# A change to a kernel

A Trainium2 kernel in raw Bass. Each change is traced through the code before it is run; then its result is given, and at the end why.

## The inputs

The reference program's inputs, by name, type and shape:

~~~text
L0_attn_x: float32 [16, 256, 128]
L0_attn_wq: float32 [16, 64, 128]
L0_attn_wk: float32 [16, 64, 128]
L0_attn_wv: float32 [16, 64, 128]
L0_attn_wo: float32 [128, 1024]
L0_ffn_w1: float32 [8, 128, 64]
L0_ffn_b1: float32 [8, 64]
L0_ffn_w2: float32 [8, 64, 128]
L0_ffn_b2: float32 [8, 128]
L0_ffn_centroids: float32 [8, 128]
L0_ffn_w_route: float32 [8, 128]
L1_attn_in_proj_w: float32 [644, 128]
L1_attn_out_proj_w: float32 [128, 256]
L1_attn_A_log: float32 [4]
L1_attn_dt_bias: float32 [4]
L1_attn_Dparam: float32 [4]
L1_attn_ln_w: float32 [256]
L1_attn_ln_b: float32 [256]
L1_attn_ni_w: float32 [128]
L1_attn_ni_b: float32 [128]
L1_attn_no_w: float32 [128]
L1_attn_no_b: float32 [128]
L1_ffn_Wqkv: float32 [6, 128, 3072]
L1_ffn_q_scale: float32 [6, 64]
L1_ffn_k_scale: float32 [6, 64]
L1_ffn_Wo: float32 [6, 1024, 128]
L1_ffn_ln_g: float32 [6, 128]
L1_ffn_ln_b: float32 [6, 128]
L1_ffn_W1: float32 [6, 128, 682]
L1_ffn_b1: float32 [6, 682]
L1_ffn_W2: float32 [6, 341, 128]
L1_ffn_b2: float32 [6, 128]
~~~

## The kernel

This version passes the check below. Parts that the changes do not touch are left out, as marked.

~~~python
from contextlib import ExitStack
import numpy as np
import concourse.bass as bass
from concourse import mybir
F32 = mybir.dt.float32
BF16 = mybir.dt.bfloat16
I32 = mybir.dt.int32
ALU = mybir.AluOpType
ACT = mybir.ActivationFunctionType
AX = mybir.AxisListType
P = 128
D = 128
NB = 16
S = 256
T = S // P
H = 16
DH = 64
INNER = H * DH
HALF = 8
NE = 8
DE = 64
EH = NE * DE
DEPTH = 6
WINDOW = 32
FI = int(D * 4 * 2 / 3)
FC = [(0, 128), (128, 128), (256, FI - 256)]
SH = 4
DI = SH * 64
NS = 64
EPS = 1e-5
LN_CAP = float(np.log(0.99))
GUARD = 95.0
STEPS = 16
MASKED = -1e30
CAUSAL = [(0, 128), (0, 256)]
LOCAL = [(0, 128), (96, 160)]
def program(nc, a, out):
    ctx = ExitStack()
    with ctx:
        def sb(name, shape, dt=F32):
            return ctx.enter_context(nc.sbuf_tensor(name, shape, dt))
        def sem(name):
            return ctx.enter_context(nc.semaphore(name))
        bank = {n: ctx.enter_context(nc.psum_tensor(n, [P, 512], F32))
# ... lines 45 to 57 left out
        ones = sb("ones", [P, P])
        rot = sb("rot", [P, 4, T, DH])
        w_big = sb("w_big", [P, 3 * INNER])
        w_o = sb("w_o", [P, 8, D])
        w_moe1 = sb("w_moe1", [P, EH])
# ... lines 63 to 73 left out
        neg_a = sb("neg_a", [P, SH])
        qk_scale = sb("qk_scale", [P, DEPTH, 2, DH])
        ln_gb = sb("ln_gb", [P, DEPTH, 2])
        w_f1 = sb("w_f1", [P, 2 * FI])
        w_f2 = sb("w_f2", [P, 3, D])
        b_f1 = sb("b_f1", [P, DEPTH, 6])
        b_f2 = sb("b_f2", [P, DEPTH, D])
        tabs = sb("tabs", [P, 4, T, DH])
        cur = sb("cur", [P, T, D])
        mid = sb("mid", [P, T, D])
# ... lines 84 to 88 left out
        kt = sb("kt", [P, H // 2, S])
        v = sb("v", [P, T, INNER])
        sq = sb("sq", [P, 2, 512])
        rq = sb("rq", [P, 8, 512])
# ... lines 93 to 98 left out
        rinv = sb("rinv", [P, T, H])
        o = sb("o", [P, T, INNER])
        ot = sb("ot", [P, 8, S])
        hid = sb("hid", [P, 3, S])
# ... lines 103 to 112 left out
        xsh = sb("xsh", [P, S])
        vs, xshs = [v, sb("v_odd", [P, T, INNER])], [xsh, sb("xsh_odd", [P, S])]
        def flat(b):
            return b[:, :, :].rearrange("p t n -> p (t n)")
# ... lines 117 to 129 left out
            c_sq.append(flat_sq[:, 0:1024].rearrange("p (t h n) -> p t h n", t=T, h=SH))
            c_bcd.append(flat_sq[:, 1024:1024 + T * 132].rearrange("p (t n) -> p t n", t=T))
            c_dec.append(flat_dec[:, 0:1536].rearrange("p (h n) -> p h n", h=SH))
            c_gm.append(flat_gm[:, 0:1536].rearrange("p (h n) -> p h n", h=SH))
        c_bt = v2[0:NS, 1536:1792]
        c_ct = v2[0:NS, 1792:2048]
        c_lb = rq2[:, 0:1024].rearrange("p (g n) -> p g n", g=8)
        c_arg = rq2[:, 1024:2048].rearrange("p (g n) -> p g n", g=8)
        c_g = rq2[:, 2048:2432]
        c_yt = rq2[:, 2560:3072].rearrange("p (c n) -> p c n", c=2)
        st_b, mv_b, sm_b = sb("st_b", [P, T, 6]), sb("mv_b", [P, T, 2]), sb("sm_b", [P, T, 2])
        dts = sb("dts", [P, 10, 8])
        dec_all = [sb("dec_even", [P, 2 * SH]), sb("dec_odd", [P, 2 * SH])]
        gmx = sb("gmx", [P, T, 12])
        flag = sb("flag", [P, 2])
        flag1 = sb("flag1", [1, 2])
        eps_c = sb("eps_c", [P, 4])
        xsf = sb("xsf", [P, S])
        carrier = sb("carrier", [P, 2])
        e_bc = vs[1][:, :, :].rearrange("p t n -> p (t n)").rearrange("p (s n) -> p s n", s=STEPS)
        e_dec = sb("e_dec", [P, STEPS, 2])
        e_x = sb("e_x", [P, 2, STEPS])
        e_y = sb("e_y", [P, 2, STEPS])
        e_h = sb("e_h", [P, 2, NS])
        e_t = sb("e_t", [P, NS])
        d_bcd = nc.dram_tensor("scratch_bcd", (S, 132), F32).ap()
        d_dec = nc.dram_tensor("scratch_dec", (S, SH), F32).ap()
        d_x = nc.dram_tensor("scratch_x", (S, DI), F32).ap()
        d_y = nc.dram_tensor("scratch_y", (S, DI), F32).ap()
        first_in, consts_in, w2_in, xrest_in = sem("first_in"), sem("consts_in"), sem("w2_in"), sem("xrest_in")
        qk_in, v_in, o_in, f_in = sem("qk_in"), sem("v_in"), sem("o_in"), sem("f_in")
        out_done = sem("out_done")
        tabs_done = sem("tabs_done")
        prep, prep_t, prep_ok = sem("prep"), sem("prep_t"), sem("prep_ok")
        slow = sem("slow")
        x_final = sem("x_final")
        def signals(prefix, names):
            return {n: sem(prefix + n) for n in names.split()}
        core = "scores max_done exp_done pt_tr pt_done pv_done o_done o_tr ot_done wo_done state_done "
        A = signals("a_", core + "mean_done xnorm_done xn_done tr_x xt_done xt_now qkt_done qk_done qk_moved tr_v v_done "
                    "route_ps sumsq_in sumsq gate_in gate_exp lg_done gate_tr gatet_done moe_h moe_gelu moe_gated moe_tr "
                    "moet_done link_p link_a alink_p")
        C = signals("c_", "mean0 rstd0 mean1 rstd1 mean2 rstd2 mean3 rstd3 xn_done tr_x xt_done zx bcd bct zx_out bcd_out "
                    "bct_out sq_out dt_in dt_exp soft lb_done cums lrow arg_done dec1 dec_done g_ps gm_done guard_ps "
                    "gmx_done flag_tr flag_out scan_ok y_ps y_out yn_done yn_tr yt_done o_ps x_done link_f link_b alink_f alink_b")
        B = signals("b_", core + "cur_in tr_x xt_done proj sq_done ssq_done ssum_done raw_done r_done rot_cos rot_sin rot_sum rot_done "
                    "qkt_ready qkt_done v_ps v_done mid_done mid_kept mid_tr midt_done back_tr back_out mean rstd xn2_done xn2_tr xt2_done "
                    "hid_ps hid_out hid_gelu hid_done f_done link_a link_n link_f alink_p alink_7 alink_f")
        prep_a, slow_dma, prob_clear = sem("prep_a"), sem("slow_dma"), sem("prob_clear")
        block = ctx.enter_context(nc.Block())
        def W2_LOADS():
            yield triu[:, :], a["triu"]
            yield later[:, :], a["later"]
            yield rot[:, :, :, :], a["rot"].rearrange("k (t p) e -> p k t e", p=P)
            yield w_in[:, :], a["w_in"]
            yield w_out[:, :, :], a["w_out"].rearrange("(c p) n -> p c n", p=P)
            yield ni[:, 0:1], a["ni_w"].rearrange("(p a) -> p a", a=1)
            yield ni[:, 1:2], a["ni_b"].rearrange("(p a) -> p a", a=1)
            yield lnw[:, :, 0], a["ln_w"].rearrange("(c p) -> p c", p=P)
            yield lnw[:, :, 1], a["ln_b"].rearrange("(c p) -> p c", p=P)
            yield now[:, 0, :], a["no_w"].rearrange("(a n) -> a n", a=1).broadcast_to((P, D))
            yield now[:, 1, :], a["no_b"].rearrange("(a n) -> a n", a=1).broadcast_to((P, D))
            for n, k in enumerate(("A_log", "dt_bias", "Dparam")):
                yield hp[:, n, :], a[k].rearrange("(a n) -> a n", a=1).broadcast_to((P, SH))
            for n, k in enumerate(("q_scale", "k_scale")):
                yield qk_scale[:, :, n, :], a[k].rearrange("(a l) e -> a l e", a=1).broadcast_to((P, DEPTH, DH))
            yield ln_gb[:, :, 0], a["f_g"]
            yield ln_gb[:, :, 1], a["f_b"]
            for c in range(6):
                f0, fn = FC[c % 3]
                f0 += FI * (c // 3)
                yield b_f1[0:fn, :, c], a["b_f1"][f0:f0 + fn, :]
            yield b_f2[:, :, :], a["b_f2"].rearrange("(a l) n -> a l n", a=1).broadcast_to((P, DEPTH, D))
        N_W2 = len(list(W2_LOADS()))
        N_CONST, N_FIRST = 6, 5
        N_TABS = T * 2 + T * 2 * 2
        def exact_scan(pool, par):
            with nc.allow_non_contiguous_dma("rare path"):
                def moved(ins):
                    ins.then_inc(slow_dma, 16)
                    pool.wait_ge(slow_dma, 16)
                    pool.dma_reset(range(slow_dma.num, slow_dma.num + 1))
                    pool.sem_clear(slow_dma)
                def did(ins):
                    ins.then_inc(slow, 1)
                    pool.wait_ge(slow, 1)
                    pool.sem_clear(slow)
                for t in range(T):
                    moved(pool.dma_start(d_bcd[P * t:P * t + P, :], c_bcd[par][:, t, :]))
                    moved(pool.dma_start(d_dec[P * t:P * t + P, :], dec_all[par][:, SH * t:SH * t + SH]))
                    moved(pool.dma_start(d_x[P * t:P * t + P, :], c_x[par][:, t, :]))
                did(pool.memset(e_h[:, :, :], 0.0))
                with pool.Fori(0, S // STEPS) as n:
                    at = n * STEPS
                    for i in range(STEPS):
                        moved(pool.dma_start(e_bc[:, i:i + 1, :],
                                             d_bcd[bass.ds(at + i, 1), 0:2 * NS].unsqueeze(0).broadcast_to((P, 1, 2 * NS))))
                    for hh in range(2):
                        for e in range(2):
                            h = 2 * hh + e
                            moved(pool.dma_start(e_dec[64 * e:64 * e + 64, :, hh],
                                                 d_dec[bass.ds(at, STEPS), h].unsqueeze(0).broadcast_to((64, STEPS))))
                        moved(pool.dma_start(e_x[:, hh, :], d_x[bass.ds(at, STEPS), P * hh:P * hh + P].rearrange("s p -> p s")))
                    for i in range(STEPS):
                        for hh in range(2):
                            hs = e_h[:, hh, :]
                            did(pool.tensor_scalar(e_t[:, :], e_bc[:, i, 0:NS], e_x[:, hh, i:i + 1], None, ALU.mult))
                            did(pool.tensor_scalar(hs, hs, e_dec[:, i, hh:hh + 1], None, ALU.mult))
                            did(pool.tensor_tensor(hs, hs, e_t[:, :], ALU.add))
                            did(pool.tensor_scalar(hs, hs, -10.0, 10.0, ALU.max, ALU.min))
                            did(pool.tensor_tensor(e_t[:, :], hs, e_bc[:, i, NS:2 * NS], ALU.mult))
                            w = NS // 2
                            while w >= 1:
                                dst = e_t[:, 0:w] if w > 1 else e_y[:, hh, i:i + 1]
                                did(pool.tensor_tensor(dst, e_t[:, 0:w], e_t[:, w:2 * w], ALU.add))
                                w //= 2
                    for hh in range(2):
                        moved(pool.dma_start(d_y[bass.ds(at, STEPS), P * hh:P * hh + P].rearrange("s p -> p s"), e_y[:, hh, :]))
                for t in range(T):
                    moved(pool.dma_start(c_y[:, t, :], d_y[P * t:P * t + P, :]))
        def wait(eng, s, n):
            if not isinstance(n, int) or n > 0:
                eng.wait_ge(s, n)
        def chain(eng, s, it, per):
            n = [0]
            def link(ins):
                n[0] += 1
                ins.then_inc(s, 1)
                eng.wait_ge(s, it * per + n[0])
                return ins
            link.n, link.sem, link.it = n, s, it
            link.per = per
            return link
        def tile_cols(span):
            return [(0, span[0][1]), (span[0][1], span[0][1] + span[1][1])]
        def pe_scores(pe, G, u, h, span, mask, q_t, k_t):
            cols = tile_cols(span)
            b = DH * (h % 2)
            wait(pe, G["exp_done"], after(u * H, h - 1))
            pe.matmul(sc[h % 2][:, 0:cols[1][1]], ident_bf[:, :], mask[:, :], start=True, stop=False)
            for t in range(T):
                k0, kn = span[t]
                m = pe.matmul(sc[h % 2][:, cols[t][0]:cols[t][1]], q_t[b:b + DH, h // 2, P * t:P * t + P],
                              k_t[b:b + DH, h // 2, k0:k0 + kn], start=False, stop=(t == T - 1))
            m.then_inc(G["scores"], 1)
        def pe_turn(pe, G, u, h, span):
            pe.wait_ge(G["exp_done"], u * H + h + 1)
            wait(pe, G["pt_done"], after(u * H, h - 1))
            q = prob[:, h % 2, :]
            pe.transpose(tp[h % 2][:, 0:128], q[:, 0:128], ident[:, :])
            pe.transpose(tp[h % 2][:, 128:256], q[:, 384:512], ident[:, :])
            if span is LOCAL:
                m = pe.transpose(tp[h % 2][:, 256:256 + WINDOW], q[0:WINDOW, 256:384], ident[0:WINDOW, 0:WINDOW])
            else:
                m = pe.transpose(tp[h % 2][:, 256:384], q[:, 256:384], ident[:, :])
            m.then_inc(G["pt_tr"], 1)
        def pe_weigh(pe, G, u, h, vals):
            pe.wait_ge(G["pt_done"], u * H + h + 1)
            if h % HALF == 0:
                wait(pe, G["o_done"], u * 2 + h // HALF)
            q = pt[:, h % 2, :]
            c = DH * (h % HALF)
            vv = [vals[:, t, h * DH:h * DH + DH] for t in range(T)]
            pe.matmul(ov[0][:, c:c + DH], q[:, 0:128], vv[0], start=True, stop=True)
            pe.matmul(ov[1][:, c:c + DH], q[:, 128:256], vv[1], start=True, stop=False)
            pe.matmul(ov[1][:, c:c + DH], q[:, 256:384], vv[0], start=False, stop=True).then_inc(G["pv_done"], 1)
        def dve_top(dve, G, u, h, span):
            cols = tile_cols(span)
            dve.wait_ge(G["scores"], u * H + h + 1)
            for t in range(T):
                m = dve.tensor_reduce(nm[:, h, t:t + 1], sc[h % 2][:, cols[t][0]:cols[t][1]], AX.X, ALU.max, negate=True)
            m.then_inc(G["max_done"], 1)
        def act_exp(act, G, u, h, span):
            cols = tile_cols(span)
            act.wait_ge(G["max_done"], u * H + h + 1)
            wait(act, G["pt_tr"], after(u * H, h - 1))
            for t in range(T):
                n = span[t][1]
                at = [0, 512 - n][t]
                m = act.activation(prob[:, h % 2, at:at + n], sc[h % 2][:, cols[t][0]:cols[t][1]], ACT.Exp,
                                   bias=nm[:, h, t:t + 1], accum_out=rs[:, t, h:h + 1])
            m.then_inc(G["exp_done"], 1)
        def after(heads, n):
            return heads + n if not isinstance(heads, int) else max(heads + n, 0)
        def pe_heads(pe, G, u, span, mask, extra):
            pe_scores(pe, G, u, 0, span, mask, qt, kt)
            pe_scores(pe, G, u, 1, span, mask, qt, kt)
            for h in range(H):
                pe_turn(pe, G, u, h, span)
                if h + 2 < H:
                    pe_scores(pe, G, u, h + 2, span, mask, qt, kt)
                if h > 0:
                    pe_weigh(pe, G, u, h - 1, v)
                extra(h)
            pe_weigh(pe, G, u, H - 1, v)
        def pe_turn_out(pe, G, u):
            for g in range(4):
                t, hf = g // 2, g % 2
                if g == 0:
                    pe.wait_ge(G["o_done"], u * 2 + 2)
                    pe.wait_ge(G["pt_done"], u * H + H)
                if g >= 2:
                    pe.wait_ge(G["ot_done"], u * 4 + g - 1)
                for j in range(4):
                    m = pe.transpose(tp[g % 2][:, 128 * j:128 * j + 128],
                                     o[:, t, 512 * hf + 128 * j:512 * hf + 128 * j + 128], ident[:, :])
                m.then_inc(G["o_tr"], 1)
        def on_dve(h):
            return h % 4 != 3
        def pt_copy(eng, G, u, h, span, copy):
            n = 256 + (WINDOW if span is LOCAL else P)
            eng.wait_ge(G["pt_tr"], u * H + h + 1)
            wait(eng, G["pv_done"], after(u * H, h - 1))
            wait(eng, G["pt_done"], u * H + h)
            copy(pt[:, h % 2, 0:n], tp[h % 2][:, 0:n]).then_inc(G["pt_done"], 1)
        def dve_heads(dve, G, u, span, link, extra):
            dve_top(dve, G, u, 0, span)
            dve_top(dve, G, u, 1, span)
            for h in range(H):
                if on_dve(h):
                    pt_copy(dve, G, u, h, span, dve.tensor_copy)
                if h + 2 < H:
                    dve_top(dve, G, u, h + 2, span)
                if h == HALF:
                    dve_norm(dve, G, u, 0, link)
                extra(h)
        def dve_norm(dve, G, u, hf, link):
            dve.wait_ge(G["pv_done"], u * H + HALF * (hf + 1))
            link(dve.reciprocal(rinv[:, :, HALF * hf:HALF * hf + HALF], rs[:, :, HALF * hf:HALF * hf + HALF]))
            for t in range(T):
                m = dve.tensor_tensor(
                    o[:, t, 512 * hf:512 * hf + 512].rearrange("p (h e) -> p h e", h=HALF),
                    ov[t][:, :].rearrange("p (h e) -> p h e", h=HALF),
                    rinv[:, t, HALF * hf:HALF * hf + HALF].unsqueeze(2).broadcast_to((P, HALF, DH)), ALU.mult)
            m.then_inc(G["o_done"], 1)
        def out_copy(eng, G, u, g, copy):
            eng.wait_ge(G["o_tr"], u * 4 + g + 1)
            wait(eng, G["ot_done"], u * 4 + g)
            t, hf = g // 2, g % 2
            copy(ot[:, 4 * hf:4 * hf + 4, P * t:P * t + P],
                 tp[g % 2][:, :].rearrange("p (c n) -> p c n", c=4)).then_inc(G["ot_done"], 1)
        def act_heads(act, G, u, span, extra):
            act_exp(act, G, u, 0, span)
            act_exp(act, G, u, 1, span)
            for h in range(H):
                if not on_dve(h):
                    pt_copy(act, G, u, h, span, lambda o_, i_: act.activation(o_, i_, ACT.Copy))
                if h + 2 < H:
                    act_exp(act, G, u, h + 2, span)
                extra(h)
        def stats(dve, link, src, s, m_v):
            dve.bn_stats(s, src).then_inc(link.sem, 1)
            link.n[0] += 1
            dve.wait_ge(link.sem, link.it * link.per + link.n[0])
            dve.tensor_copy(carrier[:, 0:1], eps_c[:, 0:1])
            return dve.bn_aggr(m_v, s)
        def rstd(act, link, m_v, r):
            link(act.activation(r[:, 1:2], m_v[:, 1:2], ACT.Ln, bias=eps_c[:, 0:1]))
            return act.activation(r[:, 0:1], r[:, 1:2], ACT.Exp, scale=-0.5)
        def a_stages(i):
            known = isinstance(i, int)
            return (not known or i < NB), (not known or i > 0)
        A_PAIR = [5, 6, 7, 8, 9, 10, 11, 12]
        def a_pe(pe, i):
            new, old = a_stages(i)
            u = i - 1
            if old:
                pe.wait_ge(A["xt_now"], u + 1)
                wait(pe, A["state_done"], u)
                for g in range(4):
                    t, c = g // 2, g % 2
# ... lines 401 to 460 left out
        def a_dve(dve, i):
# ... lines 462 to 541 left out
            dve.tensor_tensor(xs, xs, ov[0][:, 0:T * D].rearrange("p (t n) -> p t n", t=T), ALU.add
                              ).then_inc(A["state_done"], 1)
            assert link.n[0] == link.per, link.n
        def a_act(act, i):
# ... lines 546 to 593 left out
        def c_stages(i):
            known = isinstance(i, int)
            return not known or i < NB, not known or i > 0
# ... lines 597 to 673 left out
        def c_dve(dve, i, par):
# ... lines 675 to 710 left out
            if front:
# ... lines 712 to 715 left out
                dve.tensor_tensor(dts[:, 0, :].rearrange("p (t h) -> p t h", t=T), c_bcd[par][:, :, 128:132],
                                  hp[:, 1, :].unsqueeze(1).broadcast_to((P, T, SH)), ALU.add).then_inc(C["dt_in"], 1)
            if back:
                dve.wait_ge(C["flag_tr"], k + 1)
# ... lines 720 to 729 left out
            if front:
# ... lines 731 to 746 left out
                dve.wait_ge(C["soft"], i + 1)
                dve.tensor_copy(c_lb[:, :, :], d[8].unsqueeze(2).broadcast_to((P, 8, P))).then_inc(C["lb_done"], 1)
            if back:
                for t in range(T):
# ... lines 751 to 786 left out
        N_LINK_F, N_LINK_B = 22, 16
        def c_act(act, i, par):
# ... lines 789 to 792 left out
            if front:
# ... lines 794 to 811 left out
                for t in range(T):
                    act.wait_ge(C["bcd_out"], i * T + T)
                    act.activation(c_sq[par][:, t, :, 64:128], c_bcd[par][:, t, 0:NS].unsqueeze(1).broadcast_to((P, SH, NS)),
                                   ACT.Square).then_inc(C["sq_out"], 1)
            if back:
# ... lines 817 to 840 left out
        def c_pool(pool, k, par):
            pool.wait_ge(C["flag_out"], k + 1)
            pool.wait_ge(C["y_out"], k * T + T)
            pool.wait_ge(C["dec1"], k + 1)
            pool.tensor_tensor(carrier[:, 1:2], eps_c[:, 0:1], eps_c[:, 0:1], ALU.add)
            bound = pool.value_load(flag1[0:1, 0:1].bitcast(I32))
            with pool.If(bound > int(np.float32(GUARD).view(np.int32))):
                exact_scan(pool, par)
            pool.memset(flag1[0:1, 1:2], 0.0).then_inc(C["scan_ok"], 1)
        NU = DEPTH * NB
        GROUPS = [(t, k, hf) for hf in range(2) for t in range(T) for k in range(2)]
        QK_SLOT = {2 * g: g for g in range(8)}
        V_SLOT = {1: 0, 5: 1, 7: 2, 9: 3}
        TURN_SLOT = {5: 0, 7: 1, 9: 2, 11: 3, 13: 4, 15: 5}
        def b_stages(i):
            known = isinstance(i, int)
            return [not known or 0 <= i - n < NU for n in (-1, 0, 1, 2, 3)]
        def layer_of(n):
            return n // NB
        def read_out(pe, *uses):
            for there, s, n in uses:
                if there:
                    return wait(pe, s, n)
        def b_pe(pe, i, par):
# ... lines 865 to 868 left out
            def turn_qk(n, g):
                pe.wait_ge(B["rot_done"], n * 8 + g + 1)
                for j in range(4):
                    m = pe.transpose(pj[0][:, P * j:P * j + P], rq[:, g, P * j:P * j + P], ident[:, :])
                m.then_inc(B["qkt_ready"], 1)
            def turn_out(n, g, bank):
                hf, t = g // 2, g % 2
                pe.wait_ge(B["o_done"], n * 2 + hf + 1)
                for j in range(4):
                    m = pe.transpose(bank[:, P * j:P * j + P], o[:, t, 512 * hf + P * j:512 * hf + P * j + P], ident[:, :])
                m.then_inc(B["o_tr"], 1)
            def hidden(n, c, bank):
                f0, fn = FC[c]
                for a_ in range(2):
                    m = pe.matmul(bank[0:fn, S * a_:S * a_ + S], w_f1[:, FI * a_ + f0:FI * a_ + f0 + fn], xt2[:, :],
                                  start=True, stop=True)
                m.then_inc(B["hid_ps"], 1)
            def bank0(h):
# ... lines 887 to 898 left out
                if h == 4:
# ... lines 900 to 908 left out
                    if ffn:
                        pe.wait_ge(ot_out, w * 4 + 4)
                        pe.wait_ge(o_in, 16 * (layer_of(w) + 1))
                        for t in range(T):
                            for c in range(8):
# ... lines 914 to 916 left out
                if h in TURN_SLOT and new:
                    g = TURN_SLOT[h]
                    if g == 0:
                        read_out(pe, (att and not ffn, qk_out, u * 8 + 8), (ffn, B["mid_done"], w + 1))
                        if last:
                            pe.wait_ge(B["state_done"], z + 1)
                    else:
                        between = {1: (ffn, B["midt_done"], w + 1), 2: (ffn, B["back_out"], w + 1),
                                   3: (att, ot_out, u * 4 + 1), 4: (ffn, B["xt2_done"], w + 1),
# ... lines 926 to 928 left out
                if h == 6 and ffn:
                    read_out(pe, (new, qk_out, i * 8 + 1), (last, B["state_done"], z + 1))
                    pe.wait_ge(B["mid_done"], w + 1)
                    for t in range(T):
                        m = pe.transpose(pj[0][:, P * t:P * t + P], mid[:, t, :], ident[:, :])
                    m.then_inc(B["mid_tr"], 1)
                if h == 8 and ffn:
                    read_out(pe, (new, qk_out, i * 8 + 2))
                    pe.wait_ge(B["midt_done"], w + 1)
                    for t in range(T):
                        m = pe.transpose(pj[0][:, P * t:P * t + P], xsf[:, P * t:P * t + P], ident[:, :])
                    m.then_inc(B["back_tr"], 1)
                if h == 10 and att:
                    read_out(pe, (new, qk_out, i * 8 + 3), (ffn, B["back_out"], w + 1))
                    turn_out(u, 0, pj[0])
                if h == 12 and ffn:
                    read_out(pe, (new, qk_out, i * 8 + 4), (att, ot_out, u * 4 + 1))
                    pe.wait_ge(B["xn2_done"], w * T + T)
                    for t in range(T):
                        m = pe.transpose(pj[0][:, P * t:P * t + P], xn2[:, t, :], ident[:, :])
                    m.then_inc(B["xn2_tr"], 1)
                if h == 14 and nxt:
                    read_out(pe, (new, qk_out, i * 8 + 5))
                    pe.wait_ge(B["cur_in"], i + 2)
                    for t in range(T):
                        m = pe.transpose(pj[0][:, P * t:P * t + P], cur[:, t, :], ident[:, :])
                    m.then_inc(B["tr_x"], 1)
            def bank1(h):
                if h in QK_SLOT and new:
                    g = QK_SLOT[h]
                    if g == 0:
                        pe.wait_ge(B["xt_done"], i + 1)
                        pe.wait_ge(qk_in, 16 * (layer_of(i) + 1))
                    before = {0: ((last, hid_out, z * 3 + 2), (att, raw_out, u * 8 + 8)),
                              1: ((True, v_out, i * 4 + 1),),
                              2: ((ffn, ot_out, w * 4 + 4), (True, raw_out, i * 8 + 2)),
                              3: ((True, v_out, i * 4 + 2),),
                              4: ((True, v_out, i * 4 + 3),),
                              5: ((True, v_out, i * 4 + 4),),
                              6: ((att, ot_out, u * 4 + 2), (True, raw_out, i * 8 + 6)),
                              7: ((ffn, hid_out, w * 3 + 1), (True, raw_out, i * 8 + 7))}[g]
                    read_out(pe, *before)
                    t, k, hf = GROUPS[g]
                    c = INNER * k + 512 * hf
                    pe.matmul(pj[1][:, :], xshs[par][:, P * t:P * t + P], w_big[:, c:c + 512], start=True, stop=True
                              ).then_inc(B["proj"], 1)
                if h in V_SLOT and new:
                    g = V_SLOT[h]
                    if g == 0:
                        pe.wait_ge(v_in, 16 * (layer_of(i) + 1))
                    pe.wait_ge(raw_out, i * 8 + h // 2 + 1)
                    t, c = g // 2, g % 2
                    pe.matmul(pj[1][:, :], xshs[par][:, P * t:P * t + P],
                              w_big[:, 2 * INNER + 512 * c:2 * INNER + 512 * c + 512], start=True, stop=True
                              ).then_inc(B["v_ps"], 1)
                if h == 3 and ffn:
                    read_out(pe, (new, raw_out, i * 8 + 2), (last, hid_out, z * 3 + 2))
                    turn_out(w, 3, pj[1])
                if h == 11 and att:
                    read_out(pe, (new, raw_out, i * 8 + 6), (ffn, ot_out, w * 4 + 4))
                    turn_out(u, 1, pj[1])
                if h == 13 and ffn:
                    read_out(pe, (new, raw_out, i * 8 + 7), (att, ot_out, u * 4 + 2))
                    pe.wait_ge(B["xt2_done"], w + 1)
                    pe.wait_ge(f_in, 16 * 4 * (layer_of(w) + 1))
                    hidden(w, 0, pj[1])
                if h == 15 and ffn:
                    read_out(pe, (new, raw_out, i * 8 + 8), (True, hid_out, w * 3 + 1))
                    hidden(w, 1, pj[1])
            def weigh(h):
                if h == 0 and ffn:
                    pe_weigh(pe, B, w, H - 1, vs[par])
                if h > 0 and att:
                    if h == 1:
                        pe.wait_ge(v_out, u * 4 + 4)
                    pe_weigh(pe, B, u, h - 1, vs[1 - par])
            for h in range(H):
# ... lines 1006 to 1015 left out
                late = h in (1, 9)
                if not late:
                    weigh(h)
                bank1(h)
# ... lines 1020 to 1022 left out
        def shifted(dve, dst, src, done):
            dve.tensor_copy(dst[0:64, :], src[0:64, 0:S])
            dve.tensor_copy(dst[64:128, 1:S], src[64:128, 0:S - 1]).then_inc(done, 1)
        def turned(eng, n, par, g, copy):
            t, k, hf = GROUPS[g]
            eng.wait_ge(B["qkt_ready"], n * 8 + g + 1)
            wait(eng, B["qkt_done"], n * 8 + g)
            copy((kts if k else qts)[par][:, 4 * hf:4 * hf + 4, P * t:P * t + P],
                 pj[0][:, :].rearrange("p (c n) -> p c n", c=4)).then_inc(B["qkt_done"], 1)
        def raw_copy(eng, n, g, copy):
            eng.wait_ge(B["proj"], n * 8 + g + 1)
            wait(eng, B["rot_cos"], after(n * 8, g - 1))
            wait(eng, B["rot_sin"], after(n * 8, g - 1))
            copy(raw[:, g % 2, :], pj[1][:, :]).then_inc(B["raw_done"], 1)
        def turned_out(eng, n, g, bank, copy):
            hf, t = g // 2, g % 2
            eng.wait_ge(B["o_tr"], n * 4 + g + 1)
            wait(eng, B["ot_done"], n * 4 + g)
            copy(ot[:, 4 * hf:4 * hf + 4, P * t:P * t + P], bank[:, :].rearrange("p (c n) -> p c n", c=4)
                 ).then_inc(B["ot_done"], 1)
        def b_dve(dve, i, par):
# ... lines 1044 to 1048 left out
            def squares(n, g):
                if not isinstance(n, int) or n > 0:
                    dve.wait_ge(B["rot_done"], n * 8 + g - 7)
                dve.wait_ge(B["sq_done"], n * 8 + g + 1)
                dve.tensor_reduce(ss[:, g, :], sq[:, g % 2, :].rearrange("p (h e) -> p h e", h=HALF), AX.X, ALU.add
                                  ).then_inc(B["ssq_done"], 1)
                dve.wait_ge(B["ssq_done"], n * 8 + g + 1)
                dve.tensor_scalar(ss[:, g, :], ss[:, g, :], 1e-24, None, ALU.max).then_inc(B["ssum_done"], 1)
            def cos_part(n, g):
                t, k, hf = GROUPS[g]
                dve.wait_ge(B["raw_done"], n * 8 + g + 1)
                if g == 0:
                    dve.wait_ge(tabs_done, (layer_of(n) + 1) * N_TABS)
                if not isinstance(n, int) or n > 0:
                    dve.wait_ge(B["qkt_ready"], n * 8 + g - 7)
                dve.tensor_tensor(rq[:, g, :].rearrange("p (h e) -> p h e", h=HALF),
                                  raw[:, g % 2, :].rearrange("p (h e) -> p h e", h=HALF),
                                  tabs[:, 2 * k, t, :].unsqueeze(1).broadcast_to((P, HALF, DH)), ALU.mult
                                  ).then_inc(B["rot_cos"], 1)
            def copy_out(h):
# ... lines 1069 to 1076 left out
                if h == 5 and ffn:
                    dve.wait_ge(B["wo_done"], w + 1)
                    if last:
                        dve.wait_ge(B["mid_kept"], z + 1)
                    dve.tensor_tensor(mid[:, :, :], y[:, bass.ds((w % NB) * T, T), :],
                                      pj[0][:, 0:2 * D].rearrange("p (t n) -> p t n", t=T), ALU.add
                                      ).then_inc(B["mid_done"], 1)
                if h == 5 and last:
                    dve.wait_ge(B["f_done"], z + 1)
                    if not ffn:
                        dve.wait_ge(B["mid_kept"], z + 1)
                    ys = y[:, bass.ds((z % NB) * T, T), :]
                    dve.tensor_tensor(ys, ys, pj[0][:, S:S + 2 * D].rearrange("p (t n) -> p t n", t=T), ALU.add
                                      ).then_inc(B["state_done"], 1)
                if h == 7 and ffn:
                    dve.wait_ge(B["mid_tr"], w + 1)
# ... lines 1093 to 1100 left out
                if h == 13 and ffn:
                    dve.wait_ge(B["xn2_tr"], w + 1)
                    gb = ln_gb[:, bass.ds(layer_of(w), 1), :].rearrange("p a n -> p (a n)")
                    dve.tensor_scalar(xt2[:, :], pj[0][:, 0:S], gb[:, 0:1], gb[:, 1:2],
                                      ALU.mult, ALU.add).then_inc(B["xt2_done"], 1)
# ... lines 1106 to 1143 left out
        def b_act(act, i, par):
# ... lines 1145 to 1150 left out
            def factor(n, g, link):
                act.wait_ge(B["ssum_done"], n * 8 + g + 1)
                link(act.activation(ss[:, g, :], ss[:, g, :], ACT.Ln, scale=2.0 ** 20))
                act.activation(ss[:, g, :], ss[:, g, :], ACT.Exp, scale=-0.5, bias=eps_c[:, 1:2]).then_inc(B["r_done"], 1)
            def hidden_out(n, c, bank):
                fn = FC[c][1]
                act.wait_ge(B["hid_ps"], n * 3 + c + 1)
                copy(hsb[0:fn, c, :], bank[0:fn, :]).then_inc(B["hid_out"], 1)
# ... lines 1159 to 1180 left out
            def extra(h):
# ... lines 1182 to 1194 left out
                if h == 1 and last:
                    act.preload_act_table_set("gelu_and_others")
                    fb = b_f1[:, bass.ds(layer_of(z), 1), :].rearrange("p a n -> p (a n)")
                    act.wait_ge(B["hid_out"], z * 3 + 3)
                    for c, (f0, fn) in enumerate(FC):
# ... lines 1200 to 1206 left out
            for h in range(H):
                copy_out(h)
                if att and not on_dve(h):
                    pt_copy(act, B, u, h, LOCAL, copy)
                if h + 2 < H and att:
# ... lines 1212 to 1215 left out
        def b_cur(pool, n, first_layer=False):
            if not first_layer:
                pool.wait_ge(B["state_done"], n - NB + 1)
            wait(pool, B["tr_x"], n)
            pool.tensor_copy(cur[:, :, :], y[:, bass.ds((n % NB) * T, T), :]).then_inc(B["cur_in"], 1)
        def b_keep(pool, n):
            pool.wait_ge(B["mid_done"], n + 1)
            pool.tensor_tensor(y[:, bass.ds((n % NB) * T, T), :], mid[:, :, :],
                               b_f2[:, bass.ds(layer_of(n), 1), :].broadcast_to((P, T, D)), ALU.add).then_inc(B["mid_kept"], 1)
        def b_rotate(pool, i, groups):
            for g in groups:
                t, k, hf = GROUPS[g]
                src = raw[:, g % 2, :].rearrange("p (h e) -> p h e", h=HALF)
                dst = rb[:, g % 2, :].rearrange("p (h e) -> p h e", h=HALF)
                if g == 0:
                    pool.wait_ge(tabs_done, (layer_of(i) + 1) * N_TABS)
                pool.wait_ge(B["raw_done"], i * 8 + g + 1)
                for lo in (0, 32):
                    m = pool.tensor_tensor(dst[:, :, lo:lo + 32], src[:, :, 32 - lo:64 - lo],
                                           tabs[:, 2 * k + 1, t, lo:lo + 32].unsqueeze(1).broadcast_to((P, HALF, 32)), ALU.mult)
                m.then_inc(B["rot_sin"], 1)
                pool.wait_ge(B["rot_sin"], i * 8 + g + 1)
                pool.wait_ge(B["rot_cos"], i * 8 + g + 1)
                pool.tensor_tensor(rq[:, g, :], rq[:, g, :], rb[:, g % 2, :], ALU.add).then_inc(B["rot_sum"], 1)
                pool.wait_ge(B["rot_sum"], i * 8 + g + 1)
                pool.wait_ge(B["r_done"], i * 8 + g + 1)
                q = rq[:, g, :].rearrange("p (h e) -> p h e", h=HALF)
                pool.tensor_tensor(q, q, ss[:, g, :].unsqueeze(2).broadcast_to((P, HALF, DH)), ALU.mult
                                   ).then_inc(B["rot_done"], 1)
        def b_pool(pool, i, first_layer=False, keep=True):
            b_rotate(pool, i, range(0, 3))
            if keep:
                b_keep(pool, i - 2)
            b_cur(pool, i + 1, first_layer)
            b_rotate(pool, i, range(3, 8))
        @block.sync
        def _(sp):
            xin = a["x"].rearrange("b (t p) d -> p (b t) d", p=P)
            for dst, src in ((x[:, 0:T, :], xin[:, 0:T, :]), (w_big[:, :], a["w_qkv0"]), (ident[:, :], a["ident"]),
                             (cent[:, :], a["cent"]), (route[:, NE:2 * NE], a["w_route"])):
                sp.dma_start(dst, src).then_inc(first_in, 16)
            for dst, src in ((o[:, 0, 0:672], a["masks"]),
                             (w_o[:, :, :], a["w_o0"].rearrange("(c p) n -> p c n", p=P)),
                             (w_moe1[:, :], a["w_moe1"]), (w_moe2[:, :, :], a["w_moe2"].rearrange("(c p) n -> p c n", p=P)),
                             (b_moe1[:, :], a["b_moe1"]), (b_moe2[:, :], a["b_moe2"])):
                sp.dma_start(dst, src).then_inc(consts_in, 16)
            sp.dma_start(x[:, T:NB * T, :], xin[:, T:NB * T, :]).then_inc(xrest_in, 16)
            with nc.allow_non_contiguous_dma("small per-partition columns"):
                for dst, src in W2_LOADS():
                    sp.dma_start(dst, src).then_inc(w2_in, 16)
            def layer_weights(l):
                wq = a["w_qkv"][bass.ds(l, 1), :, :]
                wait(sp, B["proj"], l * NB * 8)
                sp.dma_start(w_big[:, 0:2 * INNER], wq[:, :, 0:2 * INNER].rearrange("a p n -> p (a n)")).then_inc(qk_in, 16)
                wait(sp, B["v_ps"], l * NB * 4)
                sp.dma_start(w_big[:, 2 * INNER:3 * INNER], wq[:, :, 2 * INNER:3 * INNER].rearrange("a p n -> p (a n)")
                             ).then_inc(v_in, 16)
                wait(sp, B["wo_done"], l * NB)
                sp.dma_start(w_o[:, :, :], a["w_o"][bass.ds(l, 1), :, :].rearrange("a (c p) n -> p (a c) n", p=P)
                             ).then_inc(o_in, 16)
                wait(sp, B["f_done"], l * NB)
                sp.dma_start(w_f1[:, :], a["w_f1"][bass.ds(l, 1), :, :].rearrange("a p n -> p (a n)")).then_inc(f_in, 16)
                for c, (f0, fn) in enumerate(FC):
                    sp.dma_start(w_f2[0:fn, c, :], a["w_f2"][bass.ds(l, 1), f0:f0 + fn, :].rearrange("a p n -> p (a n)")
                                 ).then_inc(f_in, 16)
            sp.wait_ge(A["wo_done"], NB * T)
            layer_weights(0)
            with sp.Fori(1, DEPTH) as l:
                layer_weights(l)
            sp.wait_ge(x_final, NB)
            sp.dma_start(out.rearrange("b (t p) d -> p (b t) d", p=P), x[:, :, :]).then_inc(out_done, 16)
            sp.wait_ge(out_done, 16)
        @block.gpsimd
        def _(pool):
            pool.memset(ones[:, :], 1.0).then_inc(prep, 1)
            pool.memset(xsh[:, :], 0.0).then_inc(prep, 1)
            pool.memset(xsf[:, :], 0.0).then_inc(prep, 1)
            pool.memset(xshs[1][:, :], 0.0).then_inc(prep, 1)
            pool.memset(eps_c[:, 0:1], EPS).then_inc(prep, 1)
            pool.memset(eps_c[:, 1:2], float(10 * np.log(2.0))).then_inc(prep, 1)
            with pool.Fori(0, NB) as u:
                for t in range(T):
                    pool.wait_ge(A["lg_done"], u + 1)
                    pool.wait_ge(A["moe_gelu"], u * T + t + 1)
                    pool.tensor_tensor(rb[:, t, :].rearrange("p (e n) -> p e n", e=NE),
                                       rb[:, t, :].rearrange("p (e n) -> p e n", e=NE),
                                       lg[:, t, 56:64].unsqueeze(2).broadcast_to((P, NE, DE)), ALU.mult
                                       ).then_inc(A["moe_gated"], 1)
            with pool.Fori(0, NB // 2) as j:
                c_pool(pool, j * 2, 0)
                c_pool(pool, j * 2 + 1, 1)
            pool.wait_ge(A["state_done"], NB)
            pool.memset(prob[:, :, 256:352], 0.0).then_inc(prob_clear, 1)
            pool.memset(pt[:, :, 256 + WINDOW:384], 0.0).then_inc(prob_clear, 1)
            def rotary_tables(l):
                for k in range(4):
                    sc_ = qk_scale[:, bass.ds(l, 1), k // 2, :]
                    for t in range(T):
                        for lo, n, at in (((0, DH, 0),) if k % 2 == 0 else ((0, 32, 32), (32, 32, 0))):
                            pool.tensor_tensor(tabs[:, k, t, lo:lo + n].unsqueeze(1), rot[:, k, t, lo:lo + n].unsqueeze(1),
                                               sc_[:, :, at:at + n], ALU.mult).then_inc(tabs_done, 1)
            pool.wait_ge(w2_in, 16 * N_W2)
            rotary_tables(0)
            b_cur(pool, 0, first_layer=True)
            b_pool(pool, 0, first_layer=True, keep=False)
            b_pool(pool, 1, first_layer=True, keep=False)
            with pool.Fori(2, NB - 1) as i:
                b_pool(pool, i, first_layer=True)
            b_pool(pool, NB - 1)
            with pool.Fori(1, DEPTH) as l:
                rotary_tables(l)
                with pool.Fori(0, NB) as b:
                    b_pool(pool, l * NB + b)
            b_keep(pool, NU - 2)
            b_keep(pool, NU - 1)
            pool.wait_ge(B["state_done"], DEPTH * NB)
            for b in range(NB):
                pool.tensor_tensor(x[:, b * T:b * T + T, :], x[:, b * T:b * T + T, :], y[:, b * T:b * T + T, :],
                                   ALU.add).then_inc(x_final, 1)
        @block.tensor
        def _(pe):
            pe.wait_ge(prep_ok, 2)
            pe.wait_ge(first_in, 16 * N_FIRST)
            pe.transpose(tp[0][:, 0:NE], cent[:, :], ident[0:NE, 0:NE]).then_inc(prep_t, 1)
            pe.wait_ge(prep_ok, 3)
            pe.wait_ge(prep, 6)
            pe.wait_ge(consts_in, 16 * N_CONST)
            a_pe(pe, 0)
            a_pe(pe, 1)
            with pe.Fori(2, NB) as i:
                a_pe(pe, i)
            a_pe(pe, NB)
            pe.wait_ge(w2_in, 16 * N_W2)
            pe.wait_ge(A["state_done"], NB)
            c_pe(pe, 0, 0)
            c_pe(pe, 1, 1)
            with pe.Fori(0, (NB - 2) // 2) as j:
                c_pe(pe, j * 2 + 2, 0)
                c_pe(pe, j * 2 + 3, 1)
            c_pe(pe, NB, 0)
            pe.wait_ge(C["x_done"], NB)
            pe.wait_ge(prob_clear, 2)
            for i in range(-1, 4):
                b_pe(pe, i, i % 2)
            with pe.Fori(0, (NU - 4) // 2) as j:
                b_pe(pe, j * 2 + 4, 0)
                b_pe(pe, j * 2 + 5, 1)
            for i in range(NU, NU + 3):
                b_pe(pe, i, i % 2)
        @block.vector
        def _(dve):
            dve.wait_ge(first_in, 16 * N_FIRST)
            dve.wait_ge(consts_in, 16 * N_CONST)
            dve.tensor_copy(ident_bf[:, :], ident[:, :])
            dve.tensor_copy(causal_bf[:, :], o[:, 0, 0:384])
            dve.tensor_copy(local_bf[:, :], o[:, 0, 384:672]).then_inc(prep_ok, 1)
            dve.wait_ge(prep_t, 1)
            dve.tensor_copy(route[:, 0:NE], tp[0][:, 0:NE]).then_inc(prep_ok, 1)
            dve.wait_ge(first_in, 16 * N_FIRST)
            dve.wait_ge(xrest_in, 16)
            a_dve(dve, 0)
            a_dve(dve, 1)
            with dve.Fori(2, NB) as i:
                a_dve(dve, i)
            a_dve(dve, NB)
            dve.wait_ge(w2_in, 16 * N_W2)
            c_dve(dve, 0, 0)
            c_dve(dve, 1, 1)
            with dve.Fori(0, (NB - 2) // 2) as j:
                c_dve(dve, j * 2 + 2, 0)
                c_dve(dve, j * 2 + 3, 1)
            c_dve(dve, NB, 0)
            for i in range(-1, 4):
                b_dve(dve, i, i % 2)
            with dve.Fori(0, (NU - 4) // 2) as j:
                b_dve(dve, j * 2 + 4, 0)
                b_dve(dve, j * 2 + 5, 1)
            for i in range(NU, NU + 3):
                b_dve(dve, i, i % 2)
        @block.scalar
        def _(act):
            act.wait_ge(first_in, 16 * N_FIRST)
            act.wait_ge(prep, 6)
            act.activation(lg[0:NE, 0, 0:1], cent[:, 0:1], ACT.Copy).then_inc(prep_a, 1)
            act.wait_ge(prep_a, 1)
            act.activation(rb[0:NE, 0, 0:D], cent[:, :], ACT.Square, accum_out=eps_c[0:NE, 2:3]).then_inc(prep_a, 1)
            act.wait_ge(prep_a, 2)
            act.activation(eps_c[0:NE, 3:4], eps_c[0:NE, 2:3], ACT.Ln, scale=2.0 ** 20).then_inc(prep_a, 1)
            act.wait_ge(prep_a, 3)
            act.activation(eps_c[0:NE, 2:3], eps_c[0:NE, 3:4], ACT.Exp, scale=-0.5, bias=eps_c[0:NE, 1:2]).then_inc(prep_a, 1)
            act.wait_ge(prep_a, 4)
            act.activation(cent[:, :], cent[:, :], ACT.Copy, scale=eps_c[0:NE, 2:3]).then_inc(prep_ok, 1)
            a_act(act, 0)
            a_act(act, 1)
            with act.Fori(2, NB) as i:
                a_act(act, i)
            a_act(act, NB)
            act.wait_ge(w2_in, 16 * N_W2)
            act.activation(neg_a[:, :], hp[:, 0, :], ACT.Exp).then_inc(prep_a, 1)
            act.wait_ge(prep_a, 5)
            act.activation(neg_a[:, :], neg_a[:, :], ACT.Copy, scale=-1.0).then_inc(prep_ok, 1)
            act.preload_act_table_set("natural_log_exp_and_others")
            c_act(act, 0, 0)
            c_act(act, 1, 1)
            with act.Fori(0, (NB - 2) // 2) as j:
                c_act(act, j * 2 + 2, 0)
                c_act(act, j * 2 + 3, 1)
            c_act(act, NB, 0)
            act.preload_act_table_set("natural_log_exp_and_others")
            for i in range(-1, 4):
                b_act(act, i, i % 2)
            with act.Fori(0, (NU - 4) // 2) as j:
                b_act(act, j * 2 + 4, 0)
                b_act(act, j * 2 + 5, 1)
            for i in range(NU, NU + 3):
                b_act(act, i, i % 2)
def host_constants():
# ... lines 1433 to 1435 left out
    def pack(m, span):
        return np.concatenate([m[P * t:P * t + P, k0:k0 + kn] for t, (k0, kn) in enumerate(span)], 1)
    half = np.arange(0, DH, 2, dtype=np.float32)
    freqs = i[:, None].astype(np.float32) * (1.0 / 10000.0 ** (half / DH)).astype(np.float32)[None, :]
    freqs = np.concatenate([freqs, freqs], -1)
    power = (i.astype(np.float32) - S // 2) / (WINDOW // 2)
    scale = (((half + 0.4 * DH) / (1.4 * DH))[None, :] ** power[:, None]).astype(np.float32)
    scale = np.concatenate([scale, scale], -1)
    cos, sin = np.cos(freqs), np.sin(freqs)
    sin = np.concatenate([-sin[:, :DH // 2], sin[:, DH // 2:]], -1)
    rot = np.stack([8 * cos * scale, 8 * sin * scale, cos / scale, sin / scale]).astype(np.float32)
    r = np.arange(P)
    return {
# ... lines 1449 to 1451 left out
        "later": np.where(r[None, :] >= r[:, None], 0.0, MASKED).astype(np.float32),
        "rot": rot,
    }
def layouts(i):
    t = np.ascontiguousarray
    g = {k: np.asarray(v) for k, v in i.items()}
    return {
        "x": g["L0_attn_x"],
        "w_qkv0": t(np.concatenate([g[k].reshape(INNER, D).T for k in ("L0_attn_wq", "L0_attn_wk", "L0_attn_wv")], 1)),
        "w_o0": t(g["L0_attn_wo"].T),
        "cent": g["L0_ffn_centroids"],
# ... lines 1463 to 1479 left out
def kernel(**inputs):
    import concourse.bacc as bacc
    from concourse.bass_utils import run_bass_kernel_spmd
    arrays = {**layouts(inputs), **host_constants()}
    nc = bacc.Bacc("TRN2", target_bir_lowering=False, num_devices=1)
    a = {n: nc.dram_tensor("in_" + n, v.shape, mybir.dt.from_np(v.dtype), kind="ExternalInput").ap()
         for n, v in arrays.items()}
    out = nc.dram_tensor("out_x", (NB, S, D), F32, kind="ExternalOutput").ap()
    program(nc, a, out)
    r = run_bass_kernel_spmd(nc, [{"in_" + n: v for n, v in arrays.items()}], core_ids=[0])
    return r.results[0]["out_x"]
~~~

## The check

Each version is built for the chip and then run in the instruction-level simulator with its race detector on. The run must end, and the outputs must be finite and agree with the reference within bounds. A version can fail by a data race, a semaphore race, a deadlock, NaN or inf, wrong values, a read of memory that it has not written, or a refusal by the build. The simulator fills memory that was never written with NaN and refuses most reads of bytes that still belong to an earlier tile. The race detector takes semaphore waits and drains, with what follows from them, as order. Queue order serves between TensorE's matmuls and transposes, except in the row-tile case below; on another engine it does not order a compute instruction's write after an earlier compute instruction's read, whatever the distance. It also counts as data races, when nothing orders them, two engines on one PSUM bank and 32-partition quadrant, reads included; two matmuls from different row tiles of one tiling mode into one bank and quadrant; and two Pool instructions in which different Q7 cores both read or both write the same 16 partitions, the cores being counted from each operand's start partition. A wait on an engine's compute instruction covers its earlier compute instructions. Most reads of SBUF or PSUM bytes last written under another tensor's name are refused, padding included.

## Change 1, to the kernel above

~~~diff
--- before.py
+++ after.py
@@ -157,7 +157,7 @@
         d_x = nc.dram_tensor("scratch_x", (S, DI), F32).ap()
         d_y = nc.dram_tensor("scratch_y", (S, DI), F32).ap()
         first_in, consts_in, w2_in, xrest_in = sem("first_in"), sem("consts_in"), sem("w2_in"), sem("xrest_in")
-        qk_in, v_in, o_in, f_in = sem("qk_in"), sem("v_in"), sem("o_in"), sem("f_in")
+        qk_in, qk2_in, v_in, o_in, f_in = sem("qk_in"), sem("qk2_in"), sem("v_in"), sem("o_in"), sem("f_in")
         out_done = sem("out_done")
         tabs_done = sem("tabs_done")
         prep, prep_t, prep_ok = sem("prep"), sem("prep_t"), sem("prep_ok")
@@ -202,7 +202,7 @@
             yield b_f2[:, :, :], a["b_f2"].rearrange("(a l) n -> a l n", a=1).broadcast_to((P, DEPTH, D))
         N_W2 = len(list(W2_LOADS()))
         N_CONST, N_FIRST = 6, 5
-        N_TABS = T * 2 + T * 2 * 2
+        N_TABS = 2 + 2 * 2
         def exact_scan(pool, par):
             with nc.allow_non_contiguous_dma("rare path"):
                 def moved(ins):
@@ -959,6 +959,8 @@
                     if g == 0:
                         pe.wait_ge(B["xt_done"], i + 1)
                         pe.wait_ge(qk_in, 16 * (layer_of(i) + 1))
+                    if g == 4:
+                        pe.wait_ge(qk2_in, 16 * (layer_of(i) + 1))
                     before = {0: ((last, hid_out, z * 3 + 2), (att, raw_out, u * 8 + 8)),
                               1: ((True, v_out, i * 4 + 1),),
                               2: ((ffn, ot_out, w * 4 + 4), (True, raw_out, i * 8 + 2)),
@@ -1265,8 +1267,12 @@
                     sp.dma_start(dst, src).then_inc(w2_in, 16)
             def layer_weights(l):
                 wq = a["w_qkv"][bass.ds(l, 1), :, :]
-                wait(sp, B["proj"], l * NB * 8)
-                sp.dma_start(w_big[:, 0:2 * INNER], wq[:, :, 0:2 * INNER].rearrange("a p n -> p (a n)")).then_inc(qk_in, 16)
+                for hf in range(2):
+                    if not isinstance(l, int):
+                        sp.wait_ge(B["proj"], l * NB * 8 - 4 * (1 - hf))
+                    sp.dma_start(w_big[:, 0:2 * INNER].rearrange("p (k n) -> p k n", k=2)[:, :, 512 * hf:512 * hf + 512],
+                                 wq[:, :, 0:2 * INNER].rearrange("a p (k n) -> p (a k) n", k=2)[:, :, 512 * hf:512 * hf + 512]
+                                 ).then_inc((qk_in, qk2_in)[hf], 16)
                 wait(sp, B["v_ps"], l * NB * 4)
                 sp.dma_start(w_big[:, 2 * INNER:3 * INNER], wq[:, :, 2 * INNER:3 * INNER].rearrange("a p n -> p (a n)")
                              ).then_inc(v_in, 16)
@@ -1282,9 +1288,12 @@
             layer_weights(0)
             with sp.Fori(1, DEPTH) as l:
                 layer_weights(l)
-            sp.wait_ge(x_final, NB)
-            sp.dma_start(out.rearrange("b (t p) d -> p (b t) d", p=P), x[:, :, :]).then_inc(out_done, 16)
-            sp.wait_ge(out_done, 16)
+            xout = out.rearrange("b (t p) d -> p (b t) d", p=P)
+            parts = [(0, NB // 2), (NB // 2, NB - 1), (NB - 1, NB)]
+            for lo, hi in parts:
+                sp.wait_ge(x_final, hi)
+                sp.dma_start(xout[:, lo * T:hi * T, :], x[:, lo * T:hi * T, :]).then_inc(out_done, 16)
+            sp.wait_ge(out_done, 16 * len(parts))
         @block.gpsimd
         def _(pool):
             pool.memset(ones[:, :], 1.0).then_inc(prep, 1)
@@ -1309,11 +1318,10 @@
             pool.memset(pt[:, :, 256 + WINDOW:384], 0.0).then_inc(prob_clear, 1)
             def rotary_tables(l):
                 for k in range(4):
-                    sc_ = qk_scale[:, bass.ds(l, 1), k // 2, :]
-                    for t in range(T):
-                        for lo, n, at in (((0, DH, 0),) if k % 2 == 0 else ((0, 32, 32), (32, 32, 0))):
-                            pool.tensor_tensor(tabs[:, k, t, lo:lo + n].unsqueeze(1), rot[:, k, t, lo:lo + n].unsqueeze(1),
-                                               sc_[:, :, at:at + n], ALU.mult).then_inc(tabs_done, 1)
+                    for lo, n, at in (((0, DH, 0),) if k % 2 == 0 else ((0, 32, 32), (32, 32, 0))):
+                        pool.tensor_tensor(tabs[:, k, :, lo:lo + n], rot[:, k, :, lo:lo + n],
+                                           qk_scale[:, bass.ds(l, 1), k // 2, at:at + n].broadcast_to((P, T, n)), ALU.mult
+                                           ).then_inc(tabs_done, 1)
             pool.wait_ge(w2_in, 16 * N_W2)
             rotary_tables(0)
             b_cur(pool, 0, first_layer=True)
@@ -1328,8 +1336,8 @@
                     b_pool(pool, l * NB + b)
             b_keep(pool, NU - 2)
             b_keep(pool, NU - 1)
-            pool.wait_ge(B["state_done"], DEPTH * NB)
             for b in range(NB):
+                pool.wait_ge(B["state_done"], (DEPTH - 1) * NB + b + 1)
                 pool.tensor_tensor(x[:, b * T:b * T + T, :], x[:, b * T:b * T + T, :], y[:, b * T:b * T + T, :],
                                    ALU.add).then_inc(x_final, 1)
         @block.tensor
~~~

### Trace

1. The hunks in order.
   - Semaphores: `qk2_in` is added.
   - `N_TABS`: `T * 2 + T * 2 * 2` becomes `2 + 2 * 2`.
   - `bank1`: at `g == 4` the PE also waits on `qk2_in`.
   - `layer_weights`: the q/k load into `w_big[:, 0:2*INNER]` is split into two DMAs (column halves `hf`), with waits on `proj` and increments of `qk_in` and `qk2_in`.
   - Output: one DMA from `x` becomes three, gated on `x_final` at 8, 15 and 16, and `out_done` is awaited at 48.
   - `rotary_tables`: the loop over `t` is folded into one 3-D instruction.
   - Final sum: the wait on `B["state_done"]` moves inside the loop over `b`.

2. Semaphore space. The named semaphores come to 15 single names up to `x_final`, 38 in `A`, 45 in `C`, 50 in `B` and 3 late ones, which is 151. One more makes 152. The Trainium skill's overview gives 256 per NeuronCore. The number that the builder reserves is not visible, but one more name is small growth. No buffer is added.

3. `N_TABS` against the increments. `k` = 0 and 2 give one instruction each, and `k` = 1 and 3 give two each, so there are 6 increments per layer. The constant is 2 + 4 = 6. `cos_part` and `b_rotate` wait for `(layer_of(n) + 1) * N_TABS`, which is 6 for layer 0, 12 for layer 1 and 36 for layer 5. After `rotary_tables(5)` the count is 36. The counts agree at both ends.

4. Operands of the folded instruction. The output `tabs[:, k, :, lo:lo + n]` is [128, 2, n]; `rot[:, k, :, lo:lo + n]` has the same shape. `qk_scale[:, bass.ds(l, 1), k // 2, at:at + n]` is [128, 1, n], broadcast to (128, 2, n). For k = 1 the pairs are (lo 0, at 32) and (lo 32, at 0), so element (t, e) gets rot times the same scale entry as before. All operands are SBUF fp32 starting at partition 0, so each Q7 core stays on its own 16 partitions and the engine is legal. `b_keep` uses the same operand form, a one-wide dynamic slice broadcast over T.

5. Is `tabs` rewritten while a reader is open? For layer l the last unit before it ends with `b_rotate` on g = 7. That waits `rot_cos` at i*8+8, which covers every DVE read of `tabs`, and `rot_sin` at i*8+8, which covers Pool's own reads. Both precede `rotary_tables(l)` in Pool's stream, so the rewrite is ordered. The same waits come after DVE's wait on `tabs_done` for the old layer, so the next increments cannot meet it.

6. Which columns does each q/k DMA cover? `w_big[:, 0:2048]` viewed as (k 2, n 1024) and cut at `512 * hf` gives columns 0:512 and 1024:1536 for hf = 0, then 512:1024 and 1536:2048 for hf = 1. The source is split likewise from `wq[:, :, 0:2*INNER]`, giving [128, 2, 512] on both sides. In `"a p (k n) -> p (a k) n"`, `a` has size 1. The existing `"a p n -> p (a n)"` on the same sliced `wq` already merges that unit dimension across a non-contiguous row. Partitions stay in dim 0, and the last dim is contiguous.

7. Which groups read which half? `GROUPS` has `hf` outermost, so g = 0..3 have hf = 0 and g = 4..7 have hf = 1. The matmul reads `c = INNER * k + 512 * hf`. Thus g = 0, at h = 0, waits `qk_in`, and g = 4, at h = 8, waits `qk2_in`; the groups between read only the half already awaited. The V groups read 2048 and above, gated by `v_in`.

8. Is the early overwrite safe? For l = 1, the hf = 0 load waits `proj >= 124`. Unit 15 counts 120 to 128, so 124 means that g = 0..3 of unit 15 are complete, the last readers of hf = 0 columns under layer 0. The hf = 1 load waits 128. For l = 5 the values are 636 and 640. A wait on a PE instruction covers its earlier ones, so older reads are closed. For the integer l = 0 neither wait is issued, and the old `wait(sp, s, 0)` also issued none; `A["wo_done"]` at NB*T stays in front.

9. Could a q/k semaphore wait be met by the wrong increment? A layer l+1 increment of `qk_in` follows `proj` at (l+1)*128-4, which the PE reaches only after passing `qk_in` at 16*(l+1). For `qk2_in` it follows `proj` at (l+1)*128, after the PE passed the g = 4 wait of every unit in that layer. Each semaphore has at most one unresolved DMA. The DMA section of the Trainium skill warns of two DMAs in flight sharing one semaphore; using two names avoids that here.

10. Can SP and PE block each other? At unit 16 the PE stands at h = 0 until `qk_in` reaches 32. SP needs `proj` 124, met during unit 15. For `qk2_in` it needs 128, met at unit 15's h = 14. SP then goes to `v_ps`, `wo_done` and `f_done`, with the same values as before. SP's preceding iteration ends with `f_done` at (l-1)*NB, long past when unit l*NB begins. There is no cycle.

11. The moved wait on `state_done`. Unit z updates `y` slot z % 16 and raises the count to z+1. For b = 0 the wait is 81, unit 80; for b = 7 it is 88, unit 87; for b = 15 it is 96, unit 95. Each slot is thus final when Pool reads it. Pool's own last writes, `b_keep(94)` and `b_keep(95)`, precede DVE's update through `mid_kept`. DVE's remaining y accesses after count 81+b concern later slots, while Pool only reads y in this loop.

12. Does anything still use `x` during the last units? The writes to `x` now overlap units up to 95. The printed B code reads `y`, `mid` and `cur` and never `x`; C's writers lie before the B units on DVE, and `state_done` carries that order. Left-out lines in `b_dve`, `b_act`, `copy_out` and `extra` cannot be judged. DVE's update of unit 95 needs `mid_kept` 96, which Pool raises before the loop, so Pool cannot starve it.

13. Output parts. `x_final` reaches b+1 after slot b. The waits at 8, 15 and 16 gate slots 0..7, 8..14 and 15, which are `x` rows 0:16, 16:30 and 30:32. A wait on one Pool instruction covers its predecessors. Later Pool writes touch other rows, and the three DRAM targets are disjoint. Three DMAs add 16 each; the only wait is 48, which no partial set of completions can reach.

14. Weighing. No fault stands. The riskiest access is the hf = 0 weight load over columns of unit l*16-1, closed by `sp.wait_ge(B["proj"], l * NB * 8 - 4 * (1 - hf))` with `hf` outermost in `GROUPS`. The remaining doubt is a hidden use of `x` in the last units. The forecast is a pass.

Verdict before the run: it passes the check (chance of passing: 91 in 100).

### Result

The version passed the check.

## Why change 1 passed

A near version failed with a semaphore race:

~~~text
SemaphoreRace: PE (I-4853) waits for semaphore $104 qk_in >= 16, which can be met by SP (I-90) (incremented it to 16) and also by SP (I-91) (incremented it to 32): on hardware the wait may pass after either.
~~~

From that version to this one:

~~~diff
--- before.py
+++ after.py
@@ -158,5 +158,5 @@
         d_y = nc.dram_tensor("scratch_y", (S, DI), F32).ap()
         first_in, consts_in, w2_in, xrest_in = sem("first_in"), sem("consts_in"), sem("w2_in"), sem("xrest_in")
-        qk_in, v_in, o_in, f_in = sem("qk_in"), sem("v_in"), sem("o_in"), sem("f_in")
+        qk_in, qk2_in, v_in, o_in, f_in = sem("qk_in"), sem("qk2_in"), sem("v_in"), sem("o_in"), sem("f_in")
         out_done = sem("out_done")
         tabs_done = sem("tabs_done")
@@ -959,7 +959,7 @@
                     if g == 0:
                         pe.wait_ge(B["xt_done"], i + 1)
-                        pe.wait_ge(qk_in, 16 * (2 * layer_of(i) + 1))
+                        pe.wait_ge(qk_in, 16 * (layer_of(i) + 1))
                     if g == 4:
-                        pe.wait_ge(qk_in, 16 * (2 * layer_of(i) + 2))
+                        pe.wait_ge(qk2_in, 16 * (layer_of(i) + 1))
                     before = {0: ((last, hid_out, z * 3 + 2), (att, raw_out, u * 8 + 8)),
                               1: ((True, v_out, i * 4 + 1),),
@@ -1273,5 +1273,5 @@
                     sp.dma_start(w_big[:, 0:2 * INNER].rearrange("p (k n) -> p k n", k=2)[:, :, 512 * hf:512 * hf + 512],
                                  wq[:, :, 0:2 * INNER].rearrange("a p (k n) -> p (a k) n", k=2)[:, :, 512 * hf:512 * hf + 512]
-                                 ).then_inc(qk_in, 16)
+                                 ).then_inc((qk_in, qk2_in)[hf], 16)
                 wait(sp, B["v_ps"], l * NB * 4)
                 sp.dma_start(w_big[:, 2 * INNER:3 * INNER], wq[:, :, 2 * INNER:3 * INNER].rearrange("a p n -> p (a n)")
~~~

The riskiest point is the q/k load split into two DMAs. For `l = 0` both are issued with no wait between them. For later layers only `proj` stands between them, and unit l*16-1 raises it without needing either new load. So the two may be in flight together and their increments may mix.

The near version put both on `qk_in`. PE waited for `16 * (2 * layer_of(i) + 1)`, which is 16 in layer 0, and the message says that I-90 or I-91 could meet it. PE could then multiply by columns not yet loaded.

`.then_inc((qk_in, qk2_in)[hf], 16)` prevents this. `g == 0` waits on `qk_in`, `g == 4` on `qk2_in`, and `GROUPS` runs `hf` outermost, so g = 0..3 read only the first half. In each later layer the next increment of either name follows a `proj` value that PE reaches only past the previous wait.

The rule is in the message and in the Trainium skill's DMA page: DMAs in flight together must not share a semaphore on which a wait counts only some of them, since completions mix. `out_done` is shared by three DMAs, but its only wait is the full 48.

On a chip. No chip run of this version is shown, and a pass in the simulator leaves that open.

The trace in hindsight. The forecast was right. Step 9 decided it: two names, one unresolved DMA on each, the same distinction that the near version lacks; step 7 ties each group to its half. Recounted: 151 + 1 = 152 semaphore names, 6 table increments per layer, `proj` 124 and 128 for l = 1, 636 and 640 for l = 5, `state_done` 81, 88 and 96, rows 0:16, 16:30 and 30:32, `out_done` 48. Step 12 rested on left-out lines, for hidden uses of `x` and for C's writers on DVE; the pass settles that the race detector found no conflict there. Step 2 left the builder's reserved semaphores open; the build accepted 152 names.

To carry over. When one DMA is split in two and a consumer waits for each part, check whether both can be in flight at once; if so, give each awaited part its own semaphore, unless the only wait is for the full total.
